# GpSimd layer-norm path reworked: a negated-mean buffer with its own semaphores, and a scale step built on it for all three norms

A Trainium2 kernel in raw Bass, reviewed for correctness before it was run.

## The reference

~~~python
import numpy as np
import jax
import jax.numpy as jnp
def _softmax(x, axis=-1):
    return jax.nn.softmax(x, axis=axis)
def _gelu(x):
    return jax.nn.gelu(x, approximate=True)
def _silu(x):
    return jax.nn.silu(x)
def _sigmoid(x):
    return jax.nn.sigmoid(x)
def _layernorm(x, axis=-1, eps=1e-05):
    m = jnp.mean(x, axis=axis, keepdims=True)
    v = jnp.var(x, axis=axis, keepdims=True)
    return (x - m) / jnp.sqrt(v + eps)
def _scatter_add(tgt, idx, src, axis=0):
    return tgt.at[idx].add(src)
def _segment_sum(src, seg, n):
    return jax.ops.segment_sum(src, seg, n)
kernel_name = 'mk_macaron_d1_jaxref_r8_245403'
def setup_inputs(seed: int=0):
    np.random.seed(seed)
    _w = jnp.asarray
    def _L0_attn_setup():
        import jax, jax.numpy as jnp
        import numpy as np
        HIDDEN = 128
        N_HEADS = 16
        D_HEAD = HIDDEN // N_HEADS
        def _rope(q, k):
            B, H, N, d = q.shape
            inv_freq = 1.0 / 10000.0 ** (jnp.arange(0, d, 2, dtype=jnp.float32) / d)
            pos = jnp.arange(N, dtype=jnp.float32)
            thetas = pos[:, None] * inv_freq[None, :]
            cos, sin = (jnp.cos(thetas), jnp.sin(thetas))
            def rot(x):
                xp = x.reshape(B, H, N, d // 2, 2)
                xx, xy = (xp[..., 0], xp[..., 1])
                rx = xx * cos - xy * sin
                ry = xx * sin + xy * cos
                return jnp.stack([rx, ry], axis=-1).reshape(B, H, N, d)
            return (rot(q), rot(k))
        key = jax.random.key(seed)
        ks = jax.random.split(key, 9)
        B, N, Hd = (4, 256, HIDDEN)
        s = 1.0 / np.sqrt(Hd)
        return {'x': jax.random.normal(ks[0], (B, N, Hd), jnp.float32), 'Wq': jax.random.normal(ks[1], (Hd, Hd), jnp.float32) * s, 'bq': jax.random.normal(ks[2], (Hd,), jnp.float32) * 0.02, 'Wk': jax.random.normal(ks[3], (Hd, Hd), jnp.float32) * s, 'bk': jax.random.normal(ks[4], (Hd,), jnp.float32) * 0.02, 'Wv': jax.random.normal(ks[5], (Hd, Hd), jnp.float32) * s, 'bv': jax.random.normal(ks[6], (Hd,), jnp.float32) * 0.02, 'Wo': jax.random.normal(ks[7], (Hd, Hd), jnp.float32) * s, 'bo': jax.random.normal(ks[8], (Hd,), jnp.float32) * 0.02}
    _L0_attn_in = _L0_attn_setup()
    def _L0_ffn_setup():
        import jax, jax.numpy as jnp
        import numpy as np
        EPS = 1e-05
        def _quantize(W):
            gamma = jnp.mean(jnp.abs(W))
            return jnp.clip(jnp.round(W / (gamma + EPS)), -1.0, 1.0)
        key = jax.random.key(seed)
        k_x, k_w1, k_b1, k_w2, k_b2 = jax.random.split(key, 5)
        n_embd = 128
        d_ff = 4 * n_embd
        B, S = (4, 512)
        bound1 = 1.0 / np.sqrt(n_embd)
        bound2 = 1.0 / np.sqrt(d_ff)
        x = jax.random.normal(k_x, (B, S, n_embd), dtype=jnp.float32)
        W1 = jax.random.uniform(k_w1, (d_ff, n_embd), jnp.float32, -bound1, bound1)
        b1 = jax.random.uniform(k_b1, (d_ff,), jnp.float32, -bound1, bound1)
        W2 = jax.random.uniform(k_w2, (n_embd, d_ff), jnp.float32, -bound2, bound2)
        b2 = jax.random.uniform(k_b2, (n_embd,), jnp.float32, -bound2, bound2)
        return {'x': x, 'W1': W1, 'b1': b1, 'W2': W2, 'b2': b2}
    _L0_ffn_in = _L0_ffn_setup()
    _d = {'L0_attn_x': _L0_attn_in['x'], 'L0_attn_Wq': _L0_attn_in['Wq'], 'L0_attn_bq': _L0_attn_in['bq'], 'L0_attn_Wk': _L0_attn_in['Wk'], 'L0_attn_bk': _L0_attn_in['bk'], 'L0_attn_Wv': _L0_attn_in['Wv'], 'L0_attn_bv': _L0_attn_in['bv'], 'L0_attn_Wo': _L0_attn_in['Wo'], 'L0_attn_bo': _L0_attn_in['bo'], 'L0_ffn_W1': _L0_ffn_in['W1'], 'L0_ffn_b1': _L0_ffn_in['b1'], 'L0_ffn_W2': _L0_ffn_in['W2'], 'L0_ffn_b2': _L0_ffn_in['b2']}
    _x0 = _d['L0_attn_x']
    _d['L0_attn_x'] = jax.random.normal(jax.random.fold_in(jax.random.key(seed), 1), (8, 512, 128), dtype=_x0.dtype)
    del _x0
    return _d
def reference(L0_attn_x, L0_attn_Wq, L0_attn_bq, L0_attn_Wk, L0_attn_bk, L0_attn_Wv, L0_attn_bv, L0_attn_Wo, L0_attn_bo, L0_ffn_W1, L0_ffn_b1, L0_ffn_W2, L0_ffn_b2):
    def _L0_attn_ref(x, Wq, bq, Wk, bk, Wv, bv, Wo, bo):
        import jax, jax.numpy as jnp
        import numpy as np
        HIDDEN = 128
        N_HEADS = 16
        D_HEAD = HIDDEN // N_HEADS
        def _rope(q, k):
            B, H, N, d = q.shape
            inv_freq = 1.0 / 10000.0 ** (jnp.arange(0, d, 2, dtype=jnp.float32) / d)
            pos = jnp.arange(N, dtype=jnp.float32)
            thetas = pos[:, None] * inv_freq[None, :]
            cos, sin = (jnp.cos(thetas), jnp.sin(thetas))
            def rot(x):
                xp = x.reshape(B, H, N, d // 2, 2)
                xx, xy = (xp[..., 0], xp[..., 1])
                rx = xx * cos - xy * sin
                ry = xx * sin + xy * cos
                return jnp.stack([rx, ry], axis=-1).reshape(B, H, N, d)
            return (rot(q), rot(k))
        B, N, _ = x.shape
        H, d = (N_HEADS, D_HEAD)
        q = (x @ Wq.T + bq).reshape(B, N, H, d).transpose(0, 2, 1, 3)
        k = (x @ Wk.T + bk).reshape(B, N, H, d).transpose(0, 2, 1, 3)
        v = (x @ Wv.T + bv).reshape(B, N, H, d).transpose(0, 2, 1, 3)
        q, k = _rope(q, k)
        scores = jnp.einsum('bhnd,bhmd->bhnm', q, k) / jnp.sqrt(jnp.asarray(d, x.dtype))
        attn = jax.nn.softmax(scores, axis=-1)
        out = jnp.einsum('bhnm,bhmd->bhnd', attn, v)
        out = out.transpose(0, 2, 1, 3).reshape(B, N, H * d)
        return out @ Wo.T + bo
    def _L0_ffn_ref(x, W1, b1, W2, b2):
        import jax, jax.numpy as jnp
        import numpy as np
        EPS = 1e-05
        def _quantize(W):
            gamma = jnp.mean(jnp.abs(W))
            return jnp.clip(jnp.round(W / (gamma + EPS)), -1.0, 1.0)
        Wq1 = _quantize(W1)
        Wq2 = _quantize(W2)
        h = jax.nn.relu(jnp.einsum('bsd,fd->bsf', x, Wq1) + b1)
        out = jnp.einsum('bsf,df->bsd', h, Wq2) + b2
        return out
    x = L0_attn_x
    x = x + 0.5 * _L0_ffn_ref(_layernorm(x, axis=-1), L0_ffn_W1, L0_ffn_b1, L0_ffn_W2, L0_ffn_b2)
    x = x + _L0_attn_ref(_layernorm(x, axis=-1), L0_attn_Wq, L0_attn_bq, L0_attn_Wk, L0_attn_bk, L0_attn_Wv, L0_attn_bv, L0_attn_Wo, L0_attn_bo)
    x = x + 0.5 * _L0_ffn_ref(_layernorm(x, axis=-1), L0_ffn_W1, L0_ffn_b1, L0_ffn_W2, L0_ffn_b2)
    return x
_drawn_inputs = setup_inputs
def setup_inputs(seed=0):
    import zlib
    import numpy as np
    out = dict(_drawn_inputs(seed))
    spreads = {}
    factors = {'L0_attn_Wq': 8.0,
     'L0_attn_bq': 8.0,
     'L0_attn_Wk': 8.0,
     'L0_attn_bk': 8.0,
     'L0_attn_Wv': 7.37,
     'L0_attn_bv': 33.914,
     'L0_attn_Wo': 8.0,
     'L0_attn_bo': 200.0,
     'L0_ffn_b1': 8.0,
     'L0_ffn_b2': 59.625}
    for name, (base, spread) in spreads.items():
        noise = np.random.default_rng([zlib.crc32(name.encode()), seed]).standard_normal(out[name].shape)
        drawn = base * np.exp(spread * noise) if base else spread * noise
        out[name] = jnp.asarray(drawn.astype(out[name].dtype))
    for name, factor in factors.items():
        out[name] = (out[name] * factor).astype(out[name].dtype)
    return out
~~~

## The kernel before

This version passed the check below.

Parts that the change does not touch are left out, as marked.

~~~python
from contextlib import ExitStack
import numpy as np
import concourse.bass as bass
from concourse import mybir
ALU = mybir.AluOpType
ACT = mybir.ActivationFunctionType
AX_X = mybir.AxisListType.X
F32 = mybir.dt.float32
F32R = mybir.dt.float32r
F16 = mybir.dt.float16
BF16 = mybir.dt.bfloat16
P = 128
B, S, D = 8, 512, 128
H = 16
DH = D // H
F = 512
T = S // P
FT = F // P
QUAD = 4
NQ = H // QUAD
NPAIR = H // 2
PARTS = 2
PROD = PARTS * PARTS * DH
ROWS_EXP = 64
MAX_AT = ROWS_EXP - PARTS
ROWS_MAX = MAX_AT
STEPS = NPAIR * T
QSTEPS = 2 * T
ALL_STEPS = B * STEPS
ALL_QUADS = B * NQ
LEAD = 12
RING = 4
UNITS = 3
WIN = 48
ODD = 16
LN_EPS = 1e-5
Q_EPS = 1e-5
SCALE = float(DH) ** -0.5
STACK_LANDED = 16 * 4
ROPE_STEPS = 5
SPLIT_STEPS = 2
COLUMNS = [slice(32 * c, 32 * c + 32) for c in range(4)]
WHOLE = [slice(0, P)]
FIRST_CONST_DMAS = 4
LATE_CONST_DMAS = 4
AHEAD = {"ffn1": 3, "attn": 2, "k": 2, "q": 2, "v": 1, "out": -1, "ffn2": -1}
PE_FIRST = """
# ... lines 48 to 80 left out
PE_STEADY = """
# ... lines 82 to 114 left out
ACT_FIRST = """
# ... lines 116 to 120 left out
ACT_STEADY = """
# ... lines 122 to 126 left out
DVE_FIRST = """
# ... lines 128 to 131 left out
DVE_STEADY = """
# ... lines 133 to 136 left out
PLANS = [PE_FIRST] + [PE_STEADY] * (B - 1)
ACT_PLANS = [ACT_FIRST] + [ACT_STEADY] * (B - 1)
DVE_PLANS = [DVE_FIRST] + [DVE_STEADY] * (B - 1)
# ... lines 140 to 151 left out
USERS = [("max", k) for k in range(LEAD)]
COUNTS = {"max": LEAD, "exp": 0}
for step in work(PLANS):
    if step[0] in ("e", "m"):
        what = "exp" if step[0] == "e" else "max"
        if COUNTS[what] < ALL_STEPS:
            USERS.append((what, COUNTS[what]))
            COUNTS[what] += 1
USE_OF = {user: use for use, user in enumerate(USERS)}
def on(kind, b):
    return {"ffn1": b + 3 < B, "proj": b + 2 < B, "values": b + 1 < B, "post": b > 0}[kind]
OPEN_BANKS = {("ffn1_up", 0): (2, 3, 4, 5), ("ffn1_up", 1): (1, 3, 4, 1), ("ffn1_up", 2): (2, 3, 4, 2), ("ffn1_up", 3): (7, 0, 7, 0)}
def first_ffn(part, j, bank):
    if part == "up":
        return [("ffn1_up", f, j, OPEN_BANKS["ffn1_up", j][f]) for f in range(FT)]
    return [(f"ffn1_{part}", t, j, bank) for t in range(T if part == "down" else 1)]
PROLOGUE = (first_ffn("T", 0, 1) + first_ffn("up", 0, 2) + first_ffn("down", 0, 6) + first_ffn("T", 1, 1)
            + [("attn_T", 0, 0, 5), ("k", 0, 0, 3), ("k_swapped", 0, 0, 4), ("q", 0, 0, 0), ("q_swapped", 0, 0, 2)]
            + first_ffn("up", 1, 1) + [("v", 0, 0, 5)] + first_ffn("down", 1, 6)
            + first_ffn("T", 2, 1) + first_ffn("up", 2, 2))
BESIDE_MAX = {LEAD - T + t: first_ffn("down", 2, 0)[t:t + 1] for t in range(T)}
FILL_BESIDE_MAX = 5
MAX_T_BEFORE = 8
TURN_FROM = {"ffn1": 4, "ffn2": 0}
OPEN_ACC = 7
OPEN_BANK = {use[0]: use[3] for use in PROLOGUE if use[0][0] in "qk"}
FILL = {("ffn1_up", 0, 0): 6, ("attn_T", 0, 0): 38, ("k", 0, 0): 3, ("ffn1_T", 0, 2): 8, ("ffn1_up", 0, 2): 8}
FILL_FIRST = 28
FILL_GAMMA = 14
FILL_BEFORE_EXP = 6
FILL_PHASE = 6
FILL_BEFORE_MAX_T = 10
END_FILL_HEADS = 4
END_FILL_OUT = 4
END_FILL_NORM = 36
END_FILL_SPLIT = 8
END_FILL_HIDDEN = 6
def wait(engine, semaphore, value):
    if value > 0:
        engine.wait_ge(semaphore, value)
def macaron_layer(nc, x, wqk, bqk, wv, bv, wo, bo, w1, b1, w2, b2, ident, rope_cos, rope_sin, out):
    with ExitStack() as ctx:
        def sb(name, shape, dt=F32):
            return ctx.enter_context(nc.sbuf_tensor(name, shape, dt))
        def psum(name, shape, dt=F32):
            return ctx.enter_context(nc.psum_tensor(name, shape, dt))
        def sem(name):
            return ctx.enter_context(nc.semaphore(name))
        resid = sb("resid", [P, B * T, D])
        probs = sb("probs", [P, RING, QUAD, S])
        q_stack = sb("q_stack", [P, 2, NPAIR, S], F32R)
        k_stack = sb("k_stack", [P, 2, NPAIR, S], F32R)
        v_heads = sb("v_heads", [P, 2, T * NPAIR, WIN])
        hidden = sb("hidden", [P, FT, S])
        w1_raw = sb("w1_raw", [P, F])
        w2_raw = sb("w2_raw", [P, FT, D])
        w1_q = sb("w1_q", [P, F], F16)
        w2_q = sb("w2_q", [P, FT, D])
        w_proj = sb("w_proj", [P, 6, D])
        b1_col = sb("b1_col", [P, FT])
        bqk_col = sb("bqk_col", [P, 4])
        rows = sb("rows", [P, 3, D])
        b2_half = sb("b2_half", [P, 1, D])
        bv_col = sb("bv_col", [P, 1])
        bv_across = sb("bv_across", [P, D])
        bo_all = sb("bo_all", [P, 1, D])
        ident_f = sb("ident_f", [P, P])
        ones_f = sb("ones_f", [P, P])
        cos_t = sb("cos_t", [P, S])
        sin_t = sb("sin_t", [P, S])
        abs_sum = sb("abs_sum", [P, 2])
        thr = sb("thr", [P, 3, 2])
        minus_half = sb("minus_half", [P, T])
        normed = {n: sb(f"normed_{n}", [P, T, D]) for n in ("ffn1", "attn", "ffn2")}
        stats = {n: sb(f"stats_{n}", [P, T, 6]) for n in normed}
        mean_var = {n: sb(f"mean_var_{n}", [P, T, 2]) for n in normed}
        var_eps = {n: sb(f"var_eps_{n}", [P, T]) for n in normed}
        rstd = {n: sb(f"rstd_{n}", [P, T]) for n in normed}
        xb = {n: sb(f"xb_{n}", [P, T, D]) for n in ("ffn1", "out", "ffn2")}
        is_low, is_high = (xb[n][:].rearrange("p t d -> p (t d)") for n in ("out", "ffn2"))
        x_hi = sb("x_hi", [P, S], F16)
        x_lo = sb("x_lo", [P, S], F16)
        x_T = sb("x_T", [P, S])
        token_halves = {n: sb(f"token_halves_{n}", [P, 2, T, D], F16) for n in ("ffn1", "ffn2")}
        x_halves = {n: sb(f"x_halves_{n}", [P, 2, S], F16) for n in ("ffn1", "ffn2")}
        qk = {n: sb(f"{n}_32", [P, S]) for n in "qk"}
        qk_swap = {n: sb(f"{n}_swap", [P, S]) for n in "qk"}
        qk_parts = {n: sb(f"{n}_parts", [P, PARTS, S], F32R) for n in "qk"}
        rope_a = {n: sb(f"rope_a_{n}", [P, S]) for n in "qk"}
        rope_b = {n: sb(f"rope_b_{n}", [P, S]) for n in "qk"}
        row_sign = sb("row_sign", [P, 1])
        still_rows = sb("still_rows", [P, S])
        maxima = sb("maxima", [P, 2, 2, QSTEPS])
        max_parts = sb("max_parts", [P, 2, PARTS, QSTEPS], F32R)
        max_T = sb("max_T", [2 * PARTS * QSTEPS, P])
        heads = sb("heads", [P, S])
        sums_inv = sb("sums_inv", [P, T, NPAIR])
        attn_out = sb("attn_out", [P, T, 2, NPAIR * DH])
        attn_T = sb("attn_T", [P, S])
        unit = psum("unit", [P, UNITS, 2, S])
        heads_acc = psum("heads_acc", [P, S])
        side = psum("side", [P, S])
        scratch = {n: nc.dram_tensor(f"{n}_scratch", [2, PARTS, PARTS, P, S], F32, kind="Internal").ap() for n in "qk"}
        s_x = [sem(f"x_landed_{j}") for j in range(B)]
        s_ident = sem("ident_landed")
        s_w1 = sem("w1_landed")
        s_w2 = sem("w2_landed")
        s_b1 = sem("b1_landed")
        s_const = sem("q_k_rope_consts_landed")
        s_late = sem("v_out_consts_landed")
        s_minus_half = sem("minus_half_set")
        s_ones = sem("ones_set")
        s_row_sign = sem("row_sign_ready")
        s_still = sem("still_rows_ready")
        s_rows_landed = [sem(f"stack_rows_landed_{k}") for k in ("even_first", "even_second", "odd_first", "odd_second")]
        s_v_fill = sem("v_heads_filled_with_constants")
        s_bv_across = sem("bv_across_ready")
        s_bv_out = sem("bv_times_wo_in_psum")
        s_bo_all = sem("output_biases_ready")
        s_b2 = sem("b2_landed")
        s_b2h = sem("b2_half_ready")
        s_abs = sem("abs_sum_ready")
        s_gamma = sem("gamma_in_psum")
        s_thr = sem("thresholds_done")
        s_wq = sem("weights_quantised")
        s_stats = {n: sem(f"stats_done_{n}") for n in normed}
        s_var = {n: sem(f"var_ready_{n}") for n in normed}
        s_vareps = {n: sem(f"var_eps_ready_{n}") for n in normed}
        s_rstd = {n: sem(f"rstd_ready_{n}") for n in normed}
        s_normed = {n: sem(f"normed_{n}_ready") for n in normed}
        s_xb = {n: sem(f"xb_{n}_ready") for n in xb}
        s_T = {n: sem(f"normed_T_{n}_in_psum") for n in normed}
        s_hi = {n: sem(f"x_hi_{n}_ready") for n in ("ffn1", "ffn2")}
        s_lo = {n: sem(f"x_lo_{n}_ready") for n in ("ffn1", "ffn2")}
        s_up = {n: sem(f"up_{n}_in_psum") for n in ("ffn1", "ffn2")}
        s_hid = {n: sem(f"hidden_{n}_ready") for n in ("ffn1", "ffn2")}
        s_down = {n: sem(f"down_{n}_in_psum") for n in ("ffn1", "ffn2")}
        s_halves = {n: sem(f"token_halves_{n}_ready") for n in ("ffn1", "ffn2")}
        s_turned = {n: sem(f"x_halves_{n}_landed") for n in ("ffn1", "ffn2")}
        s_x1 = sem("x1_ready")
        s_x2 = sem("x2_ready")
        s_y = sem("y_ready")
        s_xT = sem("x_T_ready")
        s_qk_psum = {n: sem(f"{n}_in_psum") for n in "qk"}
        s_swap_psum = {n: sem(f"{n}_swapped_in_psum") for n in "qk"}
        s_qk = {n: sem(f"{n}_32_ready") for n in "qk"}
        s_swap = {n: sem(f"{n}_swap_landed") for n in "qk"}
        s_rope = {n: sem(f"{n}_rope_steps") for n in "qk"}
        s_scratch = {n: sem(f"{n}_scratch_landed") for n in "qk"}
        s_stack_first = sem("first_quad_landed")
        s_stack = [sem(f"stack_landed_{k}") for k in ("even_first", "even_second", "odd_first", "odd_second")]
        s_v_psum = sem("v_in_psum")
        s_v = sem("v_heads_filled")
        s_scores = sem("scores_in_psum")
        s_max = sem("maxima_done")
        s_split = sem("max_split_steps")
        s_maxT_psum = sem("max_T_in_psum")
        s_maxT = sem("max_T_ready")
        s_maxrow = sem("max_rows_landed")
        s_scoresT = sem("scores_T_in_psum")
        s_exp = sem("probs_ready")
        s_pv = sem("heads_acc_steps")
# ... lines 314 to 342 left out
        def bank_of(b):
            if b == OPEN_ACC:
                return heads_acc[:]
            return side[:] if b == 0 else unit[:, UNITS - 1 - (b - 1) // 2, (b - 1) % 2, :]
        def tokens_of(b):
            return bank_of(b).rearrange("p (t d) -> p t d", t=T)
        def unit_of(use):
            return unit[:, use % UNITS, :, :]
        def unit_free(use):
            if use < UNITS:
                return None
            what, n = USERS[use - UNITS]
            return (s_max if what == "max" else s_exp), n + 1
        def bank_taken(name, arg, index, _):
            if name == "max_T":
# ... lines 358 to 360 left out
            if name in ("q", "k"):
                return (s_rope[name], 1) if index == 0 else (s_qk[name], index)
            if name.endswith("_swapped"):
                return s_rope[name[0]], 2
# ... lines 365 to 382 left out
        def batch_rows(j):
            return resid[:, j * T:(j + 1) * T, :]
        def turned_before(n, j):
            return j - TURN_FROM[n]
        def ln_apply(engine, n, j):
            engine.wait_ge(s_rstd[n], j + 1)
            if n in TURN_FROM and turned_before(n, j) > 0:
                engine.wait_ge(s_halves[n], 2 * turned_before(n, j))
            else:
                wait(engine, s_T[n], j)
            for t in range(T):
                engine.tensor_scalar(normed[n][:, t, :], resid[:, j * T + t, :], mean_var[n][:, t, 0:1],
                                     rstd[n][:, t:t + 1], ALU.subtract, ALU.mult).then_inc(s_normed[n], 1)
        def rotate_begin(engine, n, j):
            done = j * ROPE_STEPS
            engine.wait_ge(s_qk[n], j)
            wait(engine, s_rope[n], done)
            engine.tensor_tensor(rope_a[n][:], qk[n][:], cos_t[:], ALU.mult).then_inc(s_rope[n], 1)
        def rotate_end(engine, n, j):
            done = j * ROPE_STEPS
            engine.wait_ge(s_swap[n], j * 32)
            engine.tensor_tensor(rope_b[n][:], qk_swap[n][:], sin_t[:], ALU.mult).then_inc(s_rope[n], 1)
            engine.wait_ge(s_rope[n], done + 2)
            engine.tensor_tensor(rope_a[n][:], rope_a[n][:], rope_b[n][:], ALU.add).then_inc(s_rope[n], 1)
        def rope_parts(engine, n, j):
            done = j * ROPE_STEPS
            engine.wait_ge(s_rope[n], done + 3)
            wait(engine, s_scratch[n], j * 16 * PARTS)
            engine.tensor_scalar(qk_parts[n][:, 0, :], rope_a[n][:], 1.0, 0.0, ALU.mult, ALU.add).then_inc(s_rope[n], 1)
            engine.wait_ge(s_rope[n], done + 4)
            engine.tensor_tensor(qk_parts[n][:, 1, :], rope_a[n][:], qk_parts[n][:, 0, :].bitcast(F32),
                                 ALU.subtract).then_inc(s_rope[n], 1)
        @block.sync
        def _(sp):
# ... lines 417 to 461 left out
            def stack(j, hs, landed):
                for n in "qk":
                    sp.wait_ge(s_scratch[n], (j + 1) * 16 * PARTS)
                wait(sp, s_scoresT, (j - 1) * STEPS)
                for e in range(2):
                    for n, tile in (("k", k_stack), ("q", q_stack)):
# ... lines 468 to 470 left out
            def turn(n, j):
                sp.wait_ge(s_halves[n], 2 * (turned_before(n, j) + 1))
                if turned_before(n, j):
                    sp.wait_ge(s_up[n], j * FT)
# ... lines 475 to 528 left out
        def _(pe):
# ... lines 530 to 562 left out
            def values(burst):
# ... lines 564 to 567 left out
                if kt == 0 and not odd:
                    pe.wait_ge(s_v, b + 1)
                    wait(pe, s_heads, quad // 2)
                for j in range(QUAD):
                    at = (kt * 2 + half) * QUAD + j
# ... lines 573 to 576 left out
            def side_work(use, tiles=COLUMNS):
# ... lines 578 to 601 left out
                elif name in ("ffn1_T", "attn_T", "ffn2_T"):
                    pe.wait_ge(s_normed[which], (index + 1) * T)
                    for t in range(T):
                        mm = pe.transpose(to[:, t * P:(t + 1) * P], normed[which][:, t, :], ident_f[:])
                    mm.then_inc(s_T[which], 1)
                elif name in ("q", "k"):
                    pe.wait_ge(s_xT, index + 1)
# ... lines 609 to 614 left out
                elif name in ("v", "out"):
                    lhs, w = (x_T, 4) if name == "v" else (attn_T, 5)
                    pe.wait_ge(s_xT if name == "v" else s_outT, index + 1)
                    for t in range(T):
                        for cols in tiles:
                            mm = pe.matmul(to[cols, t * P:(t + 1) * P], lhs[:, t * P + cols.start:t * P + cols.stop],
                                           w_proj[:, w, :], start=True, stop=True)
                    mm.then_inc(s_v_psum if name == "v" else s_out_psum, 1)
                elif name.endswith("_up"):
                    if index < TURN_FROM[which]:
                        pe.wait_ge(s_lo[which], index + 1)
                        halves = (x_hi[:], x_lo[:])
                    else:
                        pe.wait_ge(s_turned[which], 32 * (turned_before(which, index) + 1))
                        halves = (x_halves[which][:, 0, :], x_halves[which][:, 1, :])
                    for n, part in enumerate(halves):
# ... lines 631 to 750 left out
        def _(act):
            def side_part(use):
# ... lines 753 to 757 left out
                if name == "v" and index > 0:
                    act.wait_ge(s_v_psum, index + 1)
                    wait(act, s_pv, (index - 1) * (NQ * T))
                    act.activation(v_to(index), of.rearrange("p (h k c) -> p h k c", k=2, c=DH), ACT.Copy).then_inc(s_v, 1)
                elif name == "max_T":
                    act.wait_ge(s_maxT_psum, index + 1)
                    wait(act, s_maxrow, index * 32)
                    act.activation(max_T[:], of[0:2 * PARTS * QSTEPS, 0:P], ACT.Copy).then_inc(s_maxT, 1)
                elif name == "attn_T":
                    act.wait_ge(s_T["attn"], index + 1)
                    act.activation(x_T[:], of, ACT.Copy).then_inc(s_xT, 1)
                elif name in ("ffn1_T", "ffn2_T"):
                    act.wait_ge(s_T[which], index + 1)
                    act.activation(x_hi[:], of, ACT.Copy).then_inc(s_hi[which], 1)
                elif name in ("q", "k") and index > 0:
                    act.wait_ge(s_qk_psum[name], index + 1)
                    wait(act, s_rope[name], index * ROPE_STEPS)
                    n = "qk".index(name)
                    act.activation(qk[name][:], of, ACT.Identity, bias=bqk_col[:, n:n + 1]).then_inc(s_qk[name], 1)
# ... lines 777 to 782 left out
            def exps(n):
                burst, pp = divmod(n, 2)
                if pp == 0:
                    wait(act, s_pv, burst - RING + 1)
                act.wait_ge(s_scoresT, n + 1)
                act.activation(probs[:, burst % RING, 2 * pp:2 * pp + 2, :], unit_of(USE_OF["exp", n]), ACT.Exp,
                               scale=SCALE).then_inc(s_exp, 1)
            def take_heads(half):
                act.wait_ge(s_pv, (half + 1) * 2 * T)
                wait(act, s_headsT, half)
                act.activation(heads[:], heads_acc[:], ACT.Copy).then_inc(s_heads, 1)
            act.dma_start(w1_raw[:], w1).then_inc(s_w1, 16)
# ... lines 795 to 847 left out
        def _(dve):
            def ln_stats(n, j):
                if n == "ffn1":
                    dve.wait_ge(s_x[j], 16)
                else:
                    dve.wait_ge(s_x1 if n == "attn" else s_x2, j + 1)
                wait(dve, s_var[n], j * T)
                for t in range(T):
                    dve.bn_stats(stats[n][:, t, :], resid[:, j * T + t, :]).then_inc(s_stats[n], 1)
                dve.wait_ge(s_stats[n], (j + 1) * T)
                wait(dve, s_normed[n], j * T)
                for t in range(T):
                    dve.bn_aggr(mean_var[n][:, t, :], stats[n][:, t, :]).then_inc(s_var[n], 1)
            def max_of(k):
                if k >= ALL_STEPS:
# ... lines 863 to 865 left out
                if r == 0:
                    wait(dve, s_split, (quad - 1) * SPLIT_STEPS)
                dve.tensor_reduce(maxima[:, quad % 2, :, r], unit_of(USE_OF["max", k]), AX_X, ALU.max).then_inc(s_max, 1)
            def side_part(use):
# ... lines 870 to 873 left out
                if name == "heads_T":
# ... lines 875 to 879 left out
                    dve.tensor_tensor(attn_out[:, :, arg, :].rearrange("p t (h c) -> p t h c", c=DH), per_head[:, :, :, 0:DH],
                                      sums_inv[:].unsqueeze(3).to_broadcast([P, T, NPAIR, DH]), ALU.mult).then_inc(s_attn, 1)
                elif name in ("ffn1_T", "ffn2_T"):
                    dve.wait_ge(s_hi[which], index + 1)
# ... lines 884 to 887 left out
                elif name == "out":
                    dve.wait_ge(s_out_psum, index + 1)
                    dve.wait_ge(s_xb["out"], index + 1)
                    dve.tensor_tensor(batch_rows(index), tokens_of(b), xb["out"][:], ALU.add).then_inc(s_x2, 1)
                elif name.endswith("_down") and arg == T - 1:
                    dve.wait_ge(s_down[which], index + 1)
                    dve.wait_ge(s_xb[which], index + 1)
                    dve.tensor_tensor(batch_rows(index), tokens_of(b), xb[which][:], ALU.add)\
                       .then_inc(s_x1 if which == "ffn1" else s_y, 1)
            dve.memset(ones_f[:], 1.0).then_inc(s_ones, 1)
            dve.memset(minus_half[:], -0.5).then_inc(s_minus_half, 1)
# ... lines 899 to 901 left out
            def rotate_whole(n):
                dve.wait_ge(s_qk_psum[n], 1)
                at = "qk".index(n)
                dve.scalar_tensor_tensor(out=rope_a[n][:], in0=bank_of(OPEN_BANK[n]), scalar=bqk_col[:, at:at + 1], in1=cos_t[:],
                                         op0=ALU.add, op1=ALU.mult).then_inc(s_rope[n], 1)
            def rotate_swapped(n):
                dve.wait_ge(s_swap_psum[n], 1)
                at = 2 + "qk".index(n)
                dve.scalar_tensor_tensor(out=rope_b[n][:], in0=bank_of(OPEN_BANK[n + "_swapped"]), scalar=bqk_col[:, at:at + 1],
                                         in1=sin_t[:], op0=ALU.add, op1=ALU.mult).then_inc(s_rope[n], 1)
            def rotate_sum(n):
                dve.wait_ge(s_rope[n], 2)
                dve.tensor_tensor(rope_a[n][:], rope_a[n][:], rope_b[n][:], ALU.add).then_inc(s_rope[n], 1)
            def second_part(n):
                dve.wait_ge(s_rope[n], 4)
# ... lines 917 to 920 left out
            dve.tensor_reduce(row_sign[:], ident_f[:].rearrange("p (e c) -> p e c", e=2)[:, :, MAX_AT:ROWS_EXP],
                              mybir.AxisListType.XY, ALU.add).then_inc(s_row_sign, 1)
            dve.wait_ge(s_gamma, 1)
            dve.tensor_scalar(thr[:, 0, :], side[:, 0:2], 1.0 / (F * D), Q_EPS, ALU.mult, ALU.add).then_inc(s_thr, 1)
            dve.wait_ge(s_thr, 1)
            dve.tensor_scalar(thr[:, 1, :], thr[:, 0, :], 0.5, None, ALU.mult).then_inc(s_thr, 1)
            dve.tensor_scalar(thr[:, 2, :], thr[:, 0, :], -0.5, None, ALU.mult).then_inc(s_thr, 1)
            dve.wait_ge(s_thr, 3)
            dve.tensor_scalar(is_low, w1_raw[:], thr[:, 2, 0:1], None, ALU.is_lt).then_inc(s_thr, 1)
# ... lines 930 to 935 left out
            w2_flat = w2_raw[:].rearrange("p n d -> p (n d)")
            dve.tensor_scalar(is_low, w2_flat, thr[:, 2, 1:2], 0.5, ALU.is_lt, ALU.mult).then_inc(s_thr, 1)
            dve.tensor_scalar(is_high, w2_flat, thr[:, 1, 1:2], 0.5, ALU.is_gt, ALU.mult).then_inc(s_thr, 1)
            dve.wait_ge(s_thr, 6)
            dve.tensor_tensor(w2_q[:].rearrange("p n d -> p (n d)"), is_high, is_low, ALU.subtract).then_inc(s_wq, 1)
            open_ln("ffn1", 1)
            dve.wait_ge(s_b2, 16)
            dve.tensor_scalar(b2_half[:], rows[:, 2:3, :], 0.5, None, ALU.mult).then_inc(s_b2h, 1)
            dve.wait_ge(s_late, 16 * LATE_CONST_DMAS)
            dve.tensor_copy(bv_across[:], bv_col[:].to_broadcast([P, D])).then_inc(s_bv_across, 1)
# ... lines 946 to 959 left out
            dve.wait_ge(s_bv_out, 1)
            dve.tensor_tensor(bo_all[:, 0, :], heads_acc[:, S // 2:S // 2 + D], rows[:, 1, :], ALU.add).then_inc(s_bo_all, 1)
            open_ln("ffn1", 2)
            side_part(("ffn1_down", T - 1, 1, 6))
            side_part(("ffn1_T", 0, 2, 1))
            ln_stats("attn", 1)
            for k in range(LEAD):
                max_of(k)
                if k == MAX_T_BEFORE:
                    ln_stats("ffn1", 3)
                if k == LEAD - 1:
                    ln_apply(dve, "ffn1", 3)
                for use in BESIDE_MAX.get(k - 1, ()):
                    side_part(use)
            side_part(BESIDE_MAX[LEAD - 1][-1])
            k = LEAD
            for use in work(DVE_PLANS):
# ... lines 977 to 979 left out
                elif use[0].endswith("_stats"):
                    ln_stats(use[0].split("_")[0], use[2])
                else:
                    side_part(use)
            dve.wait_ge(s_outT_psum, B - 1)
            for h, ts in enumerate(ends):
# ... lines 986 to 989 left out
                dve.tensor_tensor(attn_out[:, ts, 1, :].rearrange("p t (h c) -> p t h c", c=DH), per_head[:, :, :, 0:DH],
                                  sums_inv[:, ts, :].unsqueeze(3).to_broadcast([P, T // 2, NPAIR, DH]), ALU.mult)\
                   .then_inc(s_end_attn, 1)
            dve.wait_ge(s_xb["out"], B)
            dve.wait_ge(s_normed["ffn2"], last * T)
            for h, ts in enumerate(ends):
                dve.wait_ge(s_end_out, h + 1)
                dve.tensor_tensor(batch_rows(last)[:, ts, :], bank_of(4 + h)[:, 0:S // 2].rearrange("p (t d) -> p t d", d=D),
                                  xb["out"][:, ts, :], ALU.add).then_inc(s_end_x2, 1)
                dve.wait_ge(s_end_x2, h + 1)
                for t in range(ts.start, ts.stop):
                    dve.bn_stats(stats["ffn2"][:, t, :], resid[:, last * T + t, :]).then_inc(s_end_stats, 1)
                dve.wait_ge(s_end_stats, ts.stop)
                for t in range(ts.start, ts.stop):
                    dve.bn_aggr(mean_var["ffn2"][:, t, :], stats["ffn2"][:, t, :]).then_inc(s_end_var, 1)
            dve.wait_ge(s_halves["ffn2"], 2 * last)
            for h, ts in enumerate(ends):
                dve.wait_ge(s_end_rstd, h + 1)
                for t in range(ts.start, ts.stop):
                    dve.tensor_scalar(normed["ffn2"][:, t, :], resid[:, last * T + t, :], mean_var["ffn2"][:, t, 0:1],
                                      rstd["ffn2"][:, t:t + 1], ALU.subtract, ALU.mult).then_inc(s_end_normed, 1)
            dve.wait_ge(s_up["ffn2"], last * FT)
            for h, cols in enumerate(end_columns):
                dve.wait_ge(s_end_hi, h + 1)
                dve.tensor_tensor(x_lo[:, cols], bank_of(6 - 6 * h)[:, 0:S // 2], x_hi[:, cols], ALU.subtract).then_inc(s_end_lo, 1)
            dve.wait_ge(s_down["ffn2"], last)
            for h, cols in enumerate(end_columns):
                dve.wait_ge(s_end_up, (h + 1) * FT)
                for f in range(FT // 2, FT):
                    dve.tensor_scalar(hidden[:, f, cols], end_up_bank(h, f), b1_col[:, f:f + 1], 0.0, ALU.add, ALU.max)\
                       .then_inc(s_end_hid["dve"], 1)
            dve.wait_ge(s_end_xb, 1)
            for h, ts in enumerate(ends):
                dve.wait_ge(s_end_down, h + 1)
                dve.tensor_tensor(batch_rows(last)[:, ts, :], bank_of(5 + h)[:, 0:S // 2].rearrange("p (t d) -> p t d", d=D),
                                  xb["ffn2"][:, ts, :], ALU.add).then_inc(s_end_y, 1)
        @block.gpsimd
        def _(pool):
            def ln_rstd(n, j):
                pool.wait_ge(s_var[n], (j + 1) * T)
                wait(pool, s_rstd[n], j)
                pool.tensor_scalar(var_eps[n][:], mean_var[n][:, :, 1], LN_EPS, None, ALU.add).then_inc(s_vareps[n], 1)
                pool.wait_ge(s_vareps[n], j + 1)
                wait(pool, s_normed[n], j * T)
                pool.tensor_tensor(rstd[n][:], var_eps[n][:], minus_half[:], ALU.pow).then_inc(s_rstd[n], 1)
            def add_bias(n, j):
                before, used, bias = {"ffn1": (None, s_x1, b2_half[:]), "out": (s_x1, s_x2, bo_all[:]),
                                      "ffn2": (s_x2, s_y, b2_half[:])}[n]
                if before is None:
                    pool.wait_ge(s_x[j], 16)
                else:
                    pool.wait_ge(before, j + 1)
                wait(pool, used, j)
                pool.tensor_tensor(xb[n][:], batch_rows(j), bias.to_broadcast([P, T, D]), ALU.add).then_inc(s_xb[n], 1)
            def halve(n, j):
                done = turned_before(n, j)
                pool.wait_ge(s_normed[n], (j + 1) * T)
                wait(pool, s_turned[n], 32 * done)
                pool.tensor_scalar(token_halves[n][:, 0, :, :], normed[n][:], 1.0, 0.0, ALU.mult, ALU.add).then_inc(s_halves[n], 1)
                pool.wait_ge(s_halves[n], 2 * done + 1)
                pool.tensor_tensor(token_halves[n][:, 1, :, :], normed[n][:], token_halves[n][:, 0, :, :], ALU.subtract)\
                    .then_inc(s_halves[n], 1)
            def split_max(quad):
                pool.wait_ge(s_max, (quad + 1) * QSTEPS)
                wait(pool, s_maxT_psum, quad)
                whole = maxima[:, quad % 2, :, :]
                pool.tensor_scalar(max_parts[:, :, 0, :], whole, 1.0, 0.0, ALU.mult, ALU.add).then_inc(s_split, 1)
                pool.wait_ge(s_split, quad * SPLIT_STEPS + 1)
                pool.tensor_tensor(max_parts[:, :, 1, :], whole, max_parts[:, :, 0, :].bitcast(F32),
                                   ALU.subtract).then_inc(s_split, 1)
            pool.memset(v_heads[:], 0.0).then_inc(s_v_fill, 1)
            pool.wait_ge(s_v_fill, 1)
            pool.memset(v_heads[:].rearrange("p b h w -> p (b h) w")[:, :, DH:WIN:2 * ODD], 1.0).then_inc(s_v_fill, 1)
            pool.wait_ge(s_minus_half, 1)
            ln_rstd("ffn1", 0)
            ln_rstd("ffn1", 1)
            pool.wait_ge(s_b2h, 1)
            add_bias("ffn1", 0)
            ln_rstd("attn", 0)
            pool.wait_ge(s_normed["attn"], T)
            add_bias("ffn1", 1)
            ln_rstd("ffn1", 2)
            add_bias("ffn1", 2)
            ln_rstd("attn", 1)
            ln_apply(pool, "attn", 1)
            split_max(0)
            ln_rstd("ffn1", 3)
            rotate_begin(pool, "k", 1)
            pool.wait_ge(s_bo_all, 1)
            for b in range(B):
                if on("values", b):
                    rotate_end(pool, "k", b + 1)
                    if b == 0:
                        split_max(1)
                    rope_parts(pool, "k", b + 1)
                    rotate_begin(pool, "q", b + 1)
                if on("post", b):
                    add_bias("out", b - 1)
                if b > 0:
                    split_max(b * NQ + 1)
                if on("values", b):
                    rotate_end(pool, "q", b + 1)
                    rope_parts(pool, "q", b + 1)
                if on("ffn1", b):
                    add_bias("ffn1", b + 3)
                if on("post", b):
                    ln_rstd("ffn2", b - 1)
                if b < B:
                    split_max(b * NQ + 2)
                if on("post", b):
                    ln_apply(pool, "ffn2", b - 1)
                    halve("ffn2", b - 1)
                if on("proj", b):
                    ln_rstd("attn", b + 2)
                    ln_apply(pool, "attn", b + 2)
                if b < B:
                    split_max(b * NQ + 3)
                if on("post", b):
                    add_bias("ffn2", b - 1)
                if b + 4 < B:
                    ln_rstd("ffn1", b + 4)
                    ln_apply(pool, "ffn1", b + 4)
                    halve("ffn1", b + 4)
                if on("values", b):
                    split_max((b + 1) * NQ)
                if on("proj", b):
                    rotate_begin(pool, "k", b + 2)
            add_bias("out", last)
            pool.wait_ge(s_rstd["ffn2"], last)
            pool.wait_ge(s_normed["ffn2"], last * T)
            for h, ts in enumerate(ends):
                pool.wait_ge(s_end_var, ts.stop)
                pool.tensor_scalar(var_eps["ffn2"][:, ts], mean_var["ffn2"][:, ts, 1], LN_EPS, None, ALU.add).then_inc(s_end_vareps, 1)
                pool.wait_ge(s_end_vareps, h + 1)
                pool.tensor_tensor(rstd["ffn2"][:, ts], var_eps["ffn2"][:, ts], minus_half[:, ts], ALU.pow).then_inc(s_end_rstd, 1)
            pool.wait_ge(s_end_x2, 2)
            pool.wait_ge(s_y, last)
            pool.tensor_tensor(xb["ffn2"][:], batch_rows(last), b2_half[:].to_broadcast([P, T, D]), ALU.add).then_inc(s_end_xb, 1)
def kernel(**inputs):
    import concourse.bacc as bacc
    from concourse.bass_utils import run_bass_kernel_spmd
    def given(name, transpose=False):
        a = np.asarray(inputs[name])
        return np.ascontiguousarray(a.T if transpose else a)
    order = np.arange(D).reshape(2, 2, QUAD, DH).transpose(0, 2, 1, 3).reshape(-1)
    position = (np.arange(P)[None, :] * T + np.arange(T)[:, None]).reshape(-1).astype(np.float32)
    qk_order = np.arange(D).reshape(NPAIR, 2, DH // 2, 2).transpose(3, 2, 1, 0).reshape(-1)
    swapped = np.roll(qk_order, D // 2)
    channel = qk_order % DH
    inv_freq = (1.0 / np.float32(10000.0) ** (np.arange(0, DH, 2, dtype=np.float32) / np.float32(DH))).astype(np.float32)
    theta = (position[None, :] * inv_freq[channel // 2][:, None]).astype(np.float32)
    sign = np.where(channel % 2 == 0, -1.0, 1.0).astype(np.float32)[:, None]
    arrays = {
        "x": given("L0_attn_x"),
        "wqk": np.ascontiguousarray(np.stack([given(f"L0_attn_W{n}", True)[:, o] for o in (qk_order, swapped) for n in "qk"])),
# ... lines 1145 to 1153 left out
    args = [nc.dram_tensor(f"in_{n}", a.shape, mybir.dt.from_np(a.dtype), kind="ExternalInput").ap()
            for n, a in arrays.items()]
    out = nc.dram_tensor("out_y", (B, S, D), F32, kind="ExternalOutput").ap()
# ... lines 1157 to 1160 left out
~~~

## The change

The layer norms applied on GpSimd are rewritten as `(x + (-mean)) * rstd`. `ln_rstd` now also produces the negated means in a new `minus_mean` tile per norm, and a new `ln_scale` takes that tile and `rstd` as per-partition scalars. DVE keeps `ln_apply` with `mean_var` for the opening batches. A semaphore per norm, `s_minus_mean`, orders the new tile's write before its use.

~~~diff
--- before.py
+++ after.py
@@ -226,8 +226,9 @@
         stats = {n: sb(f"stats_{n}", [P, T, 6]) for n in normed}
         mean_var = {n: sb(f"mean_var_{n}", [P, T, 2]) for n in normed}
         var_eps = {n: sb(f"var_eps_{n}", [P, T]) for n in normed}
         rstd = {n: sb(f"rstd_{n}", [P, T]) for n in normed}
+        minus_mean = {n: sb(f"minus_mean_{n}", [P, T]) for n in normed}
         xb = {n: sb(f"xb_{n}", [P, T, D]) for n in ("ffn1", "out", "ffn2")}
         is_low, is_high = (xb[n][:].rearrange("p t d -> p (t d)") for n in ("out", "ffn2"))
         x_hi = sb("x_hi", [P, S], F16)
         x_lo = sb("x_lo", [P, S], F16)
@@ -276,8 +277,9 @@
         s_wq = sem("weights_quantised")
         s_stats = {n: sem(f"stats_done_{n}") for n in normed}
         s_var = {n: sem(f"var_ready_{n}") for n in normed}
         s_vareps = {n: sem(f"var_eps_ready_{n}") for n in normed}
+        s_minus_mean = {n: sem(f"minus_mean_ready_{n}") for n in normed}
         s_rstd = {n: sem(f"rstd_ready_{n}") for n in normed}
         s_normed = {n: sem(f"normed_{n}_ready") for n in normed}
         s_xb = {n: sem(f"xb_{n}_ready") for n in xb}
         s_T = {n: sem(f"normed_T_{n}_in_psum") for n in normed}
@@ -1031,8 +1033,19 @@
                 pool.tensor_scalar(var_eps[n][:], mean_var[n][:, :, 1], LN_EPS, None, ALU.add).then_inc(s_vareps[n], 1)
                 pool.wait_ge(s_vareps[n], j + 1)
                 wait(pool, s_normed[n], j * T)
                 pool.tensor_tensor(rstd[n][:], var_eps[n][:], minus_half[:], ALU.pow).then_inc(s_rstd[n], 1)
+                pool.tensor_scalar(minus_mean[n][:], mean_var[n][:, :, 0], -1.0, 0.0, ALU.mult, ALU.add).then_inc(s_minus_mean[n], 1)
+            def ln_scale(n, j):
+                pool.wait_ge(s_rstd[n], j + 1)
+                pool.wait_ge(s_minus_mean[n], j + 1)
+                if n in TURN_FROM and turned_before(n, j) > 0:
+                    pool.wait_ge(s_halves[n], 2 * turned_before(n, j))
+                else:
+                    wait(pool, s_T[n], j)
+                for t in range(T):
+                    pool.tensor_scalar(normed[n][:, t, :], resid[:, j * T + t, :], minus_mean[n][:, t:t + 1],
+                                       rstd[n][:, t:t + 1], ALU.add, ALU.mult).then_inc(s_normed[n], 1)
             def add_bias(n, j):
                 before, used, bias = {"ffn1": (None, s_x1, b2_half[:]), "out": (s_x1, s_x2, bo_all[:]),
                                       "ffn2": (s_x2, s_y, b2_half[:])}[n]
                 if before is None:
@@ -1070,9 +1083,9 @@
             add_bias("ffn1", 1)
             ln_rstd("ffn1", 2)
             add_bias("ffn1", 2)
             ln_rstd("attn", 1)
-            ln_apply(pool, "attn", 1)
+            ln_scale("attn", 1)
             split_max(0)
             ln_rstd("ffn1", 3)
             rotate_begin(pool, "k", 1)
             pool.wait_ge(s_bo_all, 1)
@@ -1096,20 +1109,20 @@
                     ln_rstd("ffn2", b - 1)
                 if b < B:
                     split_max(b * NQ + 2)
                 if on("post", b):
-                    ln_apply(pool, "ffn2", b - 1)
+                    ln_scale("ffn2", b - 1)
                     halve("ffn2", b - 1)
                 if on("proj", b):
                     ln_rstd("attn", b + 2)
-                    ln_apply(pool, "attn", b + 2)
+                    ln_scale("attn", b + 2)
                 if b < B:
                     split_max(b * NQ + 3)
                 if on("post", b):
                     add_bias("ffn2", b - 1)
                 if b + 4 < B:
                     ln_rstd("ffn1", b + 4)
-                    ln_apply(pool, "ffn1", b + 4)
+                    ln_scale("ffn1", b + 4)
                     halve("ffn1", b + 4)
                 if on("values", b):
                     split_max((b + 1) * NQ)
                 if on("proj", b):
~~~

## The check

The check is the build for the chip, then a run in the instruction-level simulator with its race detector on. The run must end, and the outputs must be finite and agree with the reference within bounds. The ways it can end:

A. it passes
B. a data race: two accesses to the same memory (SBUF, PSUM or DRAM) that nothing orders, a PSUM bank conflict among them
C. a semaphore race: a wait that different increments can meet, or an increment or clear that is not ordered with a wait and can change what the wait sees
D. deadlock or hang: instructions wait on each other for ever, whether the build finds the cycle, the simulator stops, or the run times out
E. NaN or inf turns up in an output or on the way
F. wrong values: finite, but they differ from the reference by more than the check allows
G. a read of memory that was never written or still holds another tile's data, or an access out of bounds
H. the build refuses the kernel: no space, an operand or instruction that the hardware rules do not allow, or a check of the builder such as low-precision accumulation
I. the chip stops the program with an error

## The review, before the run

**Numerics and layout.** `x + (-mean)` rounds exactly as `x - mean`. The negation `-1.0 * mean + 0.0` is exact, so `normed` is unchanged. `mean_var[n][:, :, 0]` has the same strided shape as the existing read of column 1. `minus_mean[n]` is `[P, T]` and is indexed `[:, t:t + 1]`, as `rstd` is. Safe.

**Space.** The declared SBUF tiles come to about 212,400 bytes per partition. The Trainium skill's page "SBUF — State Buffer" gives about 208 KiB usable, which is 212,992 bytes. Three 16-byte tiles fit, also when each is padded to 32 bytes, though little room remains. Three more semaphores should fit.

**Counts.** `s_minus_mean[n]` rises once per `ln_rstd` call.
- `ffn1` calls run 0, 1, 2, 3, then 4..7 from `b + 4`.
- `attn` calls run 0, 1, then 2..7.
- `ffn2` calls run 0..6.

Each `ln_scale(n, j)` follows `ln_rstd(n, j)` on the same queue and waits for `j + 1`. It can always be met, and only Pool increments the semaphore. No deadlock and no semaphore race. The final `ffn2` batch uses neither the new tile nor the semaphore.

**`minus_mean` itself.** The write and its use are ordered by `pool.wait_ge(s_minus_mean[n], j + 1)`. The next write follows `wait(pool, s_normed[n], j * T)`, so earlier `ln_scale` reads are done. For `ffn1` 0..3 nothing reads the tile. Successive writes there are on one engine but have no wait on `s_minus_mean` between them.

**`mean_var`, the place of least trust.** DVE rewrites it in `ln_stats`: `dve.bn_aggr(mean_var[n][:, t, :], ...)`, guarded by `wait(dve, s_normed[n], j * T)`. That guard means "batch j-1 has been normalised". It used to cover every reader:
- the `var_eps` read came before `rstd`, which came before any normalisation;
- `ln_apply` read `mean_var` itself and raised `s_normed`.

The new reader is the Pool instruction that negates `mean_var[n][:, :, 0]`, issued after the instruction that raises `s_rstd`. Where Pool runs `ln_scale`, its wait on `s_minus_mean` puts that read before `s_normed`, so the guard still holds. Where DVE runs `ln_apply`, DVE waits only for `engine.wait_ge(s_rstd[n], j + 1)`. It then raises `s_normed` without the negation having finished.

**Opening trips.**
- *`ffn1` 0 to 1.* Pool runs `ln_rstd("ffn1", 0)` and then `ln_rstd("ffn1", 1)`. After `s_rstd` reaches 1, DVE normalises batch 0 and `s_normed["ffn1"]` reaches 4. `open_ln("ffn1", 1)` then reaches `bn_aggr` with its guard of 4 met. Pool's next step after the negation waits for `s_var["ffn1"] >= 8`, which that same `bn_aggr` raises. So Pool signals nothing between the negation and the overwrite, and no chain of any kind can order them. The visible DVE waits between (`s_gamma`, `s_thr`) do not depend on it.
- *`ffn1` 1 to 2.* Pool's `add_bias("ffn1", 0)` comes after the negation. DVE probably waits on its `s_xb` in the batch-0 down step, which would order this pair through Pool's program order.
- *`ffn1` 2 to 3.* DVE reaches `ln_stats("ffn1", 3)` at `k == 8`. The last Pool signal seen in the shown lines is `s_xb["ffn1"] >= 2` or `s_rstd["ffn1"] >= 3`, both before the negation. In the shown lines nothing orders this pair.
- *`attn` 0 to 1.* Ordered through `add_bias("ffn1", 1)` and the wait on `s_xb`.
- *`ffn1` 3 to 4.* Later `s_split` waits on DVE cover it.

In time the negation runs just after `rstd`, with DVE busy on four normalisations and the quantisation. The value read would therefore very likely be right, and `minus_mean` for those batches is never used. The output is not threatened. A detector that works from semaphores would still report a DVE write against a Pool read of `mean_var_ffn1`. It passes only if the detector looks at actual overlap in time.

Chances: A 0.17, B 0.75, C 0.02, D 0.01, E 0.005, F 0.01, G 0.005, H 0.03, I 0.00.

Forecast: B

## The result

The version failed with a data race.

~~~text
RaceCondition: Single-core race (core 0)
WRITE(mean_var_ffn1) without proper synchronization with prior op READ(mean_var_ffn1) which is Pool instruction #10, but this WRITE is only synchronized with Pool instructions through #9.
Prior Instruction I-7206 :  PL TensorScalarPtr out=[dt.float32@minus_mean_ffn1_set:[[4, 128], [1, 4]]] in=[dt.float32@mean_var_ffn1_set:[[8, 128], [2, 4]], -1, 0] op0=AluOpType.mult reverse0=False op1=AluOpType.add reverse1=False apply_transpose=False is_tensor_scalar_addr=False is_scalar_tensor_tensor=False is_tensor_tensor_scan=False negate_second_output=False  update:S[minus_mean_ready_ffn1]++1
Current Instruction I-6170 : DVE BNStatsAggregate wait:S[normed_ffn1_ready]>=4 out=[dt.float32@mean_var_ffn1_set:[[8, 128], [1, 2]]] in=[dt.float32@stats_ffn1_set:[[24, 128], [1, 6]]]  update:S[var_ready_ffn1]++1
~~~

## The repair

A later version passed the same check. Against the failing version:

~~~diff
--- before.py
+++ after.py
@@ -1027,20 +1027,20 @@
                                   xb["ffn2"][:, ts, :], ALU.add).then_inc(s_end_y, 1)
         @block.gpsimd
         def _(pool):
             def ln_rstd(n, j):
                 pool.wait_ge(s_var[n], (j + 1) * T)
                 wait(pool, s_rstd[n], j)
                 pool.tensor_scalar(var_eps[n][:], mean_var[n][:, :, 1], LN_EPS, None, ALU.add).then_inc(s_vareps[n], 1)
                 pool.wait_ge(s_vareps[n], j + 1)
                 wait(pool, s_normed[n], j * T)
+                pool.tensor_scalar(minus_mean[n][:], mean_var[n][:, :, 0], -1.0, 0.0, ALU.mult, ALU.add).then_inc(s_minus_mean[n], 1)
                 pool.tensor_tensor(rstd[n][:], var_eps[n][:], minus_half[:], ALU.pow).then_inc(s_rstd[n], 1)
-                pool.tensor_scalar(minus_mean[n][:], mean_var[n][:, :, 0], -1.0, 0.0, ALU.mult, ALU.add).then_inc(s_minus_mean[n], 1)
             def ln_scale(n, j):
                 pool.wait_ge(s_rstd[n], j + 1)
                 pool.wait_ge(s_minus_mean[n], j + 1)
                 if n in TURN_FROM and turned_before(n, j) > 0:
                     pool.wait_ge(s_halves[n], 2 * turned_before(n, j))
                 else:
                     wait(pool, s_T[n], j)
                 for t in range(T):
                     pool.tensor_scalar(normed[n][:, t, :], resid[:, j * T + t, :], minus_mean[n][:, t:t + 1],
~~~

## Why

**The lines at fault.** In `ln_rstd` the change adds a second reader of `mean_var` after the instruction that announces the norm is ready:

`pool.tensor_tensor(rstd[n][:], var_eps[n][:], minus_half[:], ALU.pow).then_inc(s_rstd[n], 1)`
`pool.tensor_scalar(minus_mean[n][:], mean_var[n][:, :, 0], -1.0, 0.0, ALU.mult, ALU.add).then_inc(s_minus_mean[n], 1)`

DVE overwrites `mean_var` in `ln_stats`, behind `wait(dve, s_normed[n], j * T)`. That guard is only as good as the chain that raises `s_normed`.

**Before the change.** The only Pool read of `mean_var` in `ln_rstd` was the `var_eps` step. It precedes the `pow`, and `s_rstd` comes from the `pow`. `ln_apply` reads `mean_var` itself and raises `s_normed`. A raised `s_normed` therefore proved both readers done.

**After the change.** Where `ln_apply` runs, its only wait on `ln_rstd` is `engine.wait_ge(s_rstd[n], j + 1)`. This proves the `pow` finished and says nothing of the negation behind it. Only `ln_scale` waits on `s_minus_mean`, and for `ffn1` it is first called with batch 4.

**How the message comes about.**
- The DVE instruction carries `wait:S[normed_ffn1_ready]>=4`. With `T` = 4 and the guard `j * T`, this is `ln_stats("ffn1", 1)`.
- The Pool read must be batch 0's negation. Batch 1's `ln_rstd` waits for `s_var` >= 8, which needs all four of batch 1's `bn_aggr` done.
- Nothing stands between the `pow` and the negation in Pool's order. "Pool instruction #10" is the negation, so #9 is the `pow`.
- DVE knows Pool "through #9" by way of `s_rstd`. The negation itself raises only `s_minus_mean`, which DVE does not wait on, and no signal after it can reach DVE in time, because Pool then waits for that same `bn_aggr`.

**The repair.** It moves the negation above the `pow`; that is its only change. The `s_rstd` increment now follows the negation in Pool's order. The chain runs negation, `pow`, `s_rstd`, `ln_apply`, `s_normed`, `bn_aggr`. The negation still sits after `wait(pool, s_normed[n], j * T)`, so the reuse of `minus_mean` is guarded as before.

This is a cure and not a silenced check. By the Trainium skill's "GPSIMD Engine Reference", each core starts an instruction only after its share of the one before, and completion needs all eight cores. A finished `pow` thus implies that every core has finished its share of the negation, its read of `mean_var` included.

**Not settled.** The lines that normalise `ffn1` batch 0 are left out. That DVE does it through `ln_apply` is inferred from the message and from the `open_ln` calls. The run stopped at the first race, so whether other pairs, such as `ffn1` 2 to 3, would also be reported is not run. The same move closes them, since every call goes through `ln_rstd`.

## On a chip

By the code, the output would not be harmed: where DVE normalises a batch, that batch's `minus_mean` is never read, and where `ln_scale` does read it, the wait on `s_minus_mean` puts the negation before `s_normed`. A late negation could only store a mixed or newer mean that nobody uses, so here the checker objects to a missing ordering that has no consumer; no chip run is shown.

## The review in hindsight

The review forecast B and named the tile, both instructions and the trip. The deciding step was to ask what `s_normed` still proves once a reader is added behind the increment of `s_rstd`: "DVE waits only for `engine.wait_ge(s_rstd[n], j + 1)`. It then raises `s_normed` without the negation having finished."

It then closed the way out by Pool's program order: Pool's next step waits for "`s_var["ffn1"] >= 8`, which that same `bn_aggr` raises". That makes it certain that no later Pool signal could order this pair, whatever the left-out lines hold. The tool's "only synchronized with Pool instructions through #9" agrees with it.

It also kept the ordering fault apart from the values, noting that `minus_mean` for those batches is never used, and so did not drift to wrong values. Its reservation that a detector might look only at overlap in time was settled by the run. Its reading of `ffn1` 2 to 3 as open is neither confirmed nor refuted by the run.

## What to carry to other kernels

When an instruction that reads a shared tile is added, find the guard on the tile's next overwrite and follow it back to the increments behind it. A reader placed after the increment that starts that chain is not covered by that increment, even on the same engine. Check each consumer path separately: here one path waited on the new semaphore and the other did not. A read whose result is never used still has to be ordered against the next write to pass the race detector.
